# Conditioned transformer layer, then two-direction graph attention with edge-label bias

A Trainium2 kernel in raw Bass, and a series of changes to it. Each change is traced through the code, then its result is given.

One Python list, `ORDER`, fixes the sequence of dense products, takes, score units and value products, and every engine but the sync engine walks that list and emits its own stages from it. The tensor engine puts dense products in turn into three PSUM banks `ps_d`, and the scalar or vector engine takes each result out; `dense_ready`, `dense_act` and `dense_dve` count products and takes, and `wait_taken` turns a name into a count. Attention runs over 24 units, eight for the transformer layer and sixteen for the graph layer, through `ps_s`, `E0` or `E1`, `ps_t`, `PT` and `ps_y`, with one semaphore per step. The pool engine builds `ident`, the zeroed `Vz` and the zeroed `Kz` (the vector engine zeroes the first half of `Kz[0]`), the label sums and `rstd`, and in the graph layer subtracts the row maximum. The finished rows go into `out_tok`, which shares its memory with `x_tok`, and the sync engine stores them in the ranges of `ENDS`.

## The inputs

The reference program's inputs, by name, type and shape:

~~~text
x: float32 [32, 32, 128]
cond_1024: float32 [32, 128]
mask_BxSxSx11_ik0: int32 [32, 32, 32, 11]
L0_cond_w_ada: float32 [128, 768]
L0_cond_b_ada: float32 [768]
L0_cond_w_qkv: float32 [128, 384]
L0_cond_w_proj: float32 [128, 128]
L0_cond_b_proj: float32 [128]
L0_cond_w_mlp1: float32 [128, 512]
L0_cond_b_mlp1: float32 [512]
L0_cond_w_mlp2: float32 [512, 128]
L0_cond_b_mlp2: float32 [128]
L1_cond_W_self: float32 [128, 256]
L1_cond_b_self: float32 [128]
L1_cond_w_bias: float32 [11]
L1_cond_b_bias: float32 []
L1_cond_Wq: float32 [2, 128, 128]
L1_cond_bq: float32 [2, 128]
L1_cond_Wk: float32 [2, 128, 128]
L1_cond_bk: float32 [2, 128]
L1_cond_Wout: float32 [2, 16, 8, 128]
L1_cond_bout: float32 [2, 128]
~~~

## The kernel

This version passes the check below.

~~~python
from contextlib import ExitStack
import concourse.bass as bass
from concourse import mybir
ALU = mybir.AluOpType
ACT = mybir.ActivationFunctionType
F32 = mybir.dt.float32
I32 = mybir.dt.int32
AX = mybir.AxisListType
P = 128
B = 32
S = 32
QUAD = 32
HQ = 4
H4 = 4
C = 8
G = 8
UB = 4
HALVES = 2
BH = B // HALVES
UH = G // HALVES
TH = BH * S
M = 20
L = 11
NJ = 4
VW = HQ * C + HQ
LN_EPS = 1e-6
NEG = -9000000000000000.0
DIRS = 2
R_COND = 0
R_ADA = B
R_PROJ = R_ADA + 6
R_MLP1 = R_PROJ + 1
R_MLP2 = R_MLP1 + NJ
R_SELF = R_MLP2 + 1
R_Q = R_SELF + 1
R_K = R_Q + DIRS
R_OUT = R_K + DIRS
R_LABEL = R_OUT + DIRS
COLS = R_LABEL + L + 1
UNITS = [(0, 0, g) for g in range(G)]
for _h in range(HALVES):
    for _d in range(DIRS):
        UNITS += [(1, _d, _h * UH + _u) for _u in range(UH)]
N0 = G
WARM_UP = 20
ENDS = [(0, 4), (4, 7), (7, 8)]
PARTS = {"q": 4, "q1": 4, "k": 2, "k1": 2, "v": 4, "v1": 4, "x1tok": 2}
POOL_Q = [("q1", 0, 1), ("q1", 1, 0), ("q1", 1, 1)]
def kind_of(name):
    return name if isinstance(name, str) else name[0]
def parts_of(name):
    return 1 if name in POOL_Q else PARTS.get(kind_of(name), 1)
def take(name, *parts):
    masks = [("mask", (name, h4)) for h4 in range(H4)] if name in POOL_Q else []
    return [("take", (name, p)) for p in (parts or range(parts_of(name))) if p < parts_of(name)] + masks * (0 in (parts or (0,)))
def make(*names):
    return [("dense", n) for n in names]
def dense(*names):
    return [t for n in names for t in make(n) + take(n)]
def attention(first, count, fill, late={}):
    order = []
    last = first + count
    for s in range(first - 2, last):
        if first <= s + 1 < last:
            order += [("exp", s + 1)]
        if s + 2 < last:
            order += [("scores", s + 2), ("soft", (s + 2, s - 1 if s - 1 >= first else None))]
            order += [("sub", s + 2)] * (s + 2 >= N0)
        elif s - 1 >= first:
            order += [("soft", (None, s - 1))]
        if first <= s + 1 < last:
            order += [("turn", s + 1), ("copy", s + 1)]
        order += fill.get(s - first, [])
        if s >= first:
            order += [("values", s)]
        order += late.get(s - first, [])
    return order + [("soft", (None, last - 1))]
ORDER = (
    dense(("cmod", 0), ("xnT", 0)) + make(("q", 0), ("k", 0)) + take(("k", 0)) + take(("q", 0))
    + attention(0, 8, {
        -2: make(("v", 0)) + take(("v", 0), 0, 1) + [("norm1", 0)],
        -1: take(("v", 0), 2, 3) + [("norm1", 1)] + dense(("xnT", 1)),
        0: make(("q", 1), ("k", 1)) + take(("q", 1), 0, 1) + take(("k", 1), 0),
        1: take(("q", 1), 2, 3) + take(("k", 1), 1) + make(("v", 1)),
        2: take(("v", 1), 0, 1) + dense(("cmod", 1)),
        3: take(("v", 1), 2, 3) + dense("qz"),
        4: dense(("yT", 0)) + make(("proj", 0)) + take(("proj", 0)),
        5: make(("x1tok", 0)) + take(("x1tok", 0), 0),
        6: [("edges", 0)] + take(("x1tok", 0), 1) + make(("xn2T", 0)) + take(("xn2T", 0)),
        7: dense(("mlp1", 0, 0))})
    + make(("yT", 1), ("mlp1", 0, 1)) + take(("yT", 1)) + take(("mlp1", 0, 1))
    + make(("proj", 1), ("mlp1", 0, 2)) + take(("mlp1", 0, 2)) + take(("proj", 1))
    + make(("mlp1", 0, 3), ("x1tok", 1)) + take(("mlp1", 0, 3)) + take(("x1tok", 1), 0)
    + make(("mlp2", 0)) + take(("x1tok", 1), 1) + make(("xn2T", 1)) + take(("mlp2", 0)) + take(("xn2T", 1))
    + make(("rowsum", 0), ("mlp1", 1, 0)) + take(("rowsum", 0)) + take(("mlp1", 1, 0))
    + make(("self", 0), ("mlp1", 1, 1)) + take(("self", 0)) + take(("mlp1", 1, 1))
    + make(("q1", 0, 0), ("mlp1", 1, 2)) + take(("mlp1", 1, 2)) + take(("q1", 0, 0))
    + make(("k1", 0, 0), ("mlp1", 1, 3)) + take(("k1", 0, 0)) + take(("mlp1", 1, 3))
    + attention(8, 16, {
        -2: make(("v1", 0, 0), ("mlp2", 1)) + take(("v1", 0, 0), 0, 1) + take(("mlp2", 1)),
        -1: take(("v1", 0, 0), 2, 3) + make(("q1", 0, 1)) + take(("q1", 0, 1), 0) + make(("k1", 0, 1)),
        0: take(("q1", 0, 1), 1, 2) + take(("k1", 0, 1), 0),
        1: take(("q1", 0, 1), 3) + take(("k1", 0, 1), 1) + make(("v1", 0, 1)),
        2: take(("v1", 0, 1), 0, 1) + dense(("rowsum", 1)),
        3: take(("v1", 0, 1), 2, 3) + dense(("self", 1)) + make(("q1", 1, 0)),
        4: take(("q1", 1, 0), 0, 1) + make(("k1", 1, 0)) + take(("k1", 1, 0), 0),
        5: take(("k1", 1, 0), 1) + take(("q1", 1, 0), 2, 3),
        6: make(("v1", 1, 0)) + take(("v1", 1, 0), 0) + make(("q1", 1, 1)),
        7: take(("v1", 1, 0), 1, 2) + take(("q1", 1, 1), 0),
        8: take(("v1", 1, 0), 3) + take(("q1", 1, 1), 1, 2) + make(("k1", 1, 1)),
        9: take(("q1", 1, 1), 3) + take(("k1", 1, 1)),
        10: make(("v1", 1, 1)) + take(("v1", 1, 1), 0, 1),
        11: take(("v1", 1, 1), 2) + dense(("yfT", 0)),
        12: take(("v1", 1, 1), 3) + dense(("out", 0))})
    + dense(("yfT", 1), ("out", 1), ("yfT", 2), ("out", 2))
)
DENSE = [i for stage, i in ORDER if stage == "dense"]
TAKES = [i for stage, i in ORDER if stage == "take"]
ACT_PARTS = {"k": (0, 1), "v": (0, 1, 2, 3), "k1": (0, 1), "v1": (0, 1, 2, 3), "qz": (0,), "yT": (0,), "mlp1": (0,),
             "out": (0,), ("q1", 0, 0): (0, 1, 2, 3)}
ADA_CHUNKS = [(0, 2), (2, 6)]
def by_act(name, part):
    if name in POOL_Q:
        return True
    return part in ACT_PARTS.get(name, ACT_PARTS.get(kind_of(name), ()))
def last_takes(act):
    names = [name for name, part in TAKES if by_act(name, part) == act]
    return [n for i, n in enumerate(names) if n not in names[i + 1:]]
def is_last_part(name, part):
    parts = [p for n, p in TAKES if n == name and by_act(n, p) == by_act(name, part)]
    return parts[-1] == part
def program(nc, cols, x_tok, xT, adj, w_ada, w_qkv, w_rest, out):
    x_dram, xT_dram, cols_dram, adj_dram = x_tok, xT, cols, adj
    with ExitStack() as ctx:
        def sb(name, shape, dt=F32):
            return ctx.enter_context(nc.sbuf_tensor(name, shape, dt))
        def sem(name):
            return ctx.enter_context(nc.semaphore(name))
        ident = sb("ident", [P, P])
        ones = sb("ones", [P, P])
        head_mask = sb("head_mask", [P, 3, H4])
        minus_half = sb("minus_half", [P, UH])
        cols = sb("cols", [P, COLS])
        wb = cols[:, R_LABEL:R_LABEL + L]
        bb = cols[:, R_LABEL + L:COLS]
        silu_t = sb("silu_t", [P, 2, B])
        silu_c = sb("silu_c", [P, B])
        cmod = sb("cmod", [P, 6, B])
        bout_sum = sb("bout_sum", [P, 1])
        bq_masked = sb("bq_masked", [P, DIRS, H4])
        qz = sb("qz", [P, B])
        x_tok = sb("x_tok", [P, G, P])
        xn_tok = sb("xn_tok", [P, G, P])
        stats = sb("stats", [P, G, 6])
        meanvar = sb("meanvar", [P, G, 2])
        var_eps = sb("var_eps", [P, G])
        rstd = sb("rstd", [P, 2, G])
        xT = sb("xT", [P, B, S])
        xm = sb("xm", [P, B, S])
        xm2 = xm
        gated = sb("gated", [P, B, S])
        x1T = sb("x1T", [P, B, S])
        x2T = sb("x2T", [P, B, S])
        zeroed_q = sb("zeroed_q", [P, BH, S])
        selfT = sb("selfT", [P, B, S])
        hidden = sb("hidden", [P, NJ, TH])
        y_tok = sb("y_tok", [P, G, P])
        yT = sb("yT", [P, B * S])
        y_dir = [yT[:, :].rearrange("p (g f) -> p g f", f=P), y_tok[:, :, :]]
        Qm = [sb(f"Qm{d}", [P, B, H4, S]) for d in range(DIRS)]
        Kz = [sb(f"Kz{d}", [P, B, HQ, S]) for d in range(DIRS)]
        Vz = [sb(f"Vz{d}", [P, B, H4, VW]) for d in range(DIRS)]
        E0 = sb("E0", [P, 3, UB * HQ, S])
        E1 = sb("E1", [P, 3, UB * HQ, S])
        q_flat = sb("q_flat", [P, 2, BH, S])
        PT = sb("PT", [P, 2, UB, P])
        neg_max = sb("neg_max", [P, 3, UB * HQ])
        rden = sb("rden", [P, 2, H4, HQ])
        w_ada_sb = sb("w_ada_sb", [P, 6 * P])
        w_qkv_sb = sb("w_qkv_sb", [P, 3 * P])
        w_rest_sb = sb("w_rest_sb", [P, 17, P])
        w_proj_sb = w_rest_sb[:, 0, :]
        w_mlp1_sb = w_rest_sb[:, 1:1 + NJ, :]
        w_mlp2_sb = w_rest_sb[:, 5:5 + NJ, :]
        w_cols = w_rest_sb[:, 9:17, :]
        adj_i = Qm[1][:, :, :, :].rearrange("p b h s -> p (b h s)")[:, 0:G * S * L].bitcast(I32)\
            .rearrange("p (g r) -> p g r", g=G)
        adj_f = sb("adj_f", [P, G, S, L])
        label_sum = sb("label_sum", [P, G, S])
        label_bias = sb("label_bias", [P, G, S])
        masked = sb("masked", [P, G, S])
        bias_dir = sb("bias_dir", [P, DIRS, G, S])
        bias_rep = sb("bias_rep", [P, DIRS, B, M])
        bias_dram = nc.dram_tensor("bias_dram", (S, DIRS, B, M), F32, kind="Internal").ap()
        out_tok = x_tok
        outT = x1T
        rT = gated
        W_SELF_X, W_SELF_Q, W_Q, W_K, W_OUT = 0, 1, 2, 4, 6
        def bank(name):
            return ctx.enter_context(nc.psum_tensor(name, [P, 512], F32))
        ps_s = [bank(f"ps_s{i}") for i in range(2)]
        ps_t = bank("ps_t")
        ps_y = [bank(f"ps_y{i}") for i in range(2)]
        ps_d = [bank(f"ps_d{i}") for i in range(3)]
        ld = {n: sem("ld_" + n) for n in ("cols", "x0", "x1", "ada", "qkv", "xT", "adj", "rest")}
        stored = sem("stored")
        ident_ready = sem("ident_ready")
        consts_ready = sem("consts_ready")
        kz_ready = sem("kz_ready")
        kz1_ready = sem("kz1_ready")
        vz_ready = [sem(f"vz_ready{d}") for d in range(DIRS)]
        dense_ready = sem("dense_ready")
        dense_act = sem("dense_act")
        dense_dve = sem("dense_dve")
        scores_ready = sem("scores_ready")
        scores_read = sem("scores_read")
        shifted = sem("shifted")
        exp_ready = sem("exp_ready")
        max_ready = sem("max_ready")
        rden_ready = sem("rden_ready")
        q_masked = sem("q_masked")
        masks_ready = sem("masks_ready")
        turned = sem("turned")
        pt_ready = sem("pt_ready")
        values_ready = sem("values_ready")
        y_ready = sem("y_ready")
        own = sem("own")
        var_ready = sem("var_ready")
        rstd_ready = sem("rstd_ready")
        xn_ready = sem("xn_ready")
        x1_ready = sem("x1_ready")
        x2_ready = sem("x2_ready")
        silu_e = sem("silu_e")
        silu_ready = sem("silu_ready")
        ysum_ready = sem("ysum_ready")
        outT_ready = sem("outT_ready")
        adj_ready = sem("adj_ready")
        labels_ready = sem("labels_ready")
        pool_own = sem("pool_own")
        bias_ready = sem("bias_ready")
        bias_out = sem("bias_out")
        bias_spread = sem("bias_spread")
        def wait_taken(engine, name):
            for sem_taken, act in ((dense_act, True), (dense_dve, False)):
                names = last_takes(act)
                if name in names:
                    engine.wait_ge(sem_taken, names.index(name) + 1)
        def psum_of(name):
            return ps_d[DENSE.index(name) % len(ps_d)]
        block = ctx.enter_context(nc.Block())
        @block.sync
        def _(sp):
            sp.dma_start(cols[:, :], cols_dram).then_inc(ld["cols"], 16)
            sp.dma_start(w_ada_sb[:, :], w_ada).then_inc(ld["ada"], 16)
            sp.dma_start(w_qkv_sb[:, :], w_qkv).then_inc(ld["qkv"], 16)
            sp.dma_start(adj_i[:, :, :], adj_dram).then_inc(ld["adj"], 16)
            sp.dma_start(w_rest_sb[:, :, :], w_rest.rearrange("p (j o) -> p j o", o=P)).then_inc(ld["rest"], 16)
            sp.wait_ge(bias_ready, 2)
            for b in range(UB):
                sp.dma_start(bias_dram[:, :, b:B:UB, :], bias_dir[QUAD * b:QUAD * b + QUAD, :, :, 0:M])\
                  .then_inc(bias_out, 16)
            sp.wait_ge(bias_out, 16 * UB)
            for h4 in range(H4):
                sp.dma_start(bias_rep[QUAD * h4:QUAD * h4 + QUAD, :, :, :], bias_dram).then_inc(bias_spread, 16)
            o_v = out.rearrange("(g b) s f -> (b s) g f", b=UB)
            for e, (g0, g1) in enumerate(ENDS):
                wait_taken(sp, ("out", e))
                sp.dma_start(o_v[:, g0:g1, :], out_tok[:, g0:g1, :]).then_inc(stored, 16)
            sp.wait_ge(stored, 16 * len(ENDS))
        @block.gpsimd
        def _(pool):
            pool.memset(ident[:, :], 0.0).then_inc(pool_own, 1)
            pool.wait_ge(pool_own, 1)
            pool.affine_select(out=ident[:, :], in_=ident[:, :], compare_op=ALU.not_equal, fill=1.0, base=0,
                               pattern=[[-1, P]], channel_multiplier=1).then_inc(ident_ready, 1)
            pool.memset(minus_half[:, :], -0.5).then_inc(pool_own, 1)
            def ones_block(d, bs):
                for hq in range(HQ):
                    pool.memset(Vz[d][QUAD * hq:QUAD * hq + QUAD, bs, :, HQ * C + hq], 1.0).then_inc(vz_ready[d], 1)
            def rstd_of(layer, h):
                pool.wait_ge(var_ready, HALVES * layer + h + 1)
                pool.tensor_tensor(rstd[:, layer, h * UH:(h + 1) * UH], var_eps[:, h * UH:(h + 1) * UH],
                                   minus_half[:, :], ALU.pow).then_inc(rstd_ready, 1)
            pool.memset(Vz[0][:, 0:BH, :, :], 0.0).then_inc(pool_own, 1)
            pool.wait_ge(pool_own, 3)
            rstd_of(0, 0)
            pool.wait_ge(rstd_ready, 1)
            ones_block(0, slice(0, BH))
            pool.wait_ge(vz_ready[0], HQ)
            pool.memset(Kz[0][:, BH:B, :, :], 0.0).then_inc(kz_ready, 1)
            rstd_of(0, 1)
            pool.memset(Vz[0][:, BH:B, :, :], 0.0).then_inc(pool_own, 1)
            pool.wait_ge(pool_own, 4)
            pool.wait_ge(rstd_ready, 2)
            ones_block(0, slice(BH, B))
            pool.wait_ge(vz_ready[0], HALVES * HQ)
            pool.memset(E1[:, :, :, M:S], 0.0)
            pool.memset(ones[:, :], 1.0).then_inc(consts_ready, 1)
            own_n = 4
            pool.wait_ge(adj_ready, 1)
            for l in range(1, L):
                a = adj_f[:, :, :, 0] if l == 1 else label_sum[:, :, :]
                if l > 1:
                    pool.wait_ge(pool_own, own_n)
                pool.tensor_tensor(label_sum[:, :, :], a, adj_f[:, :, :, l], ALU.add).then_inc(pool_own, 1)
                own_n += 1
            pool.wait_ge(ld["cols"], 16)
            pool.wait_ge(pool_own, own_n)
            for g in range(0, G, 2):
                flat = adj_f[:, g:g + 2, :, :].rearrange("p g j l -> p (g j) l")
                pool.tensor_tensor(flat, flat, wb.unsqueeze(1).broadcast_to([P, 2 * S, L]), ALU.mult).then_inc(pool_own, 1)
                own_n += 1
            for l in range(1, L):
                a = adj_f[:, :, :, 0] if l == 1 else label_bias[:, :, :]
                pool.wait_ge(pool_own, own_n)
                ins = pool.tensor_tensor(label_bias[:, :, :], a, adj_f[:, :, :, l], ALU.add)
                if l == L - 1:
                    ins.then_inc(labels_ready, 1)
                else:
                    ins.then_inc(pool_own, 1)
                own_n += l < L - 1
            rstd_of(1, 0)
            pool.memset(Kz[1][:, :, :, :], 0.0).then_inc(kz1_ready, 1)
            pool.memset(Vz[1][:, :, :, :], 0.0).then_inc(pool_own, 1)
            own_n += 1
            pool.wait_ge(pool_own, own_n)
            ones_block(1, slice(0, B))
            pool.wait_ge(vz_ready[1], HQ)
            rstd_of(1, 1)
            for stage, i in ORDER:
                if stage == "sub":
                    pool.wait_ge(max_ready, i + 1)
                    e, nm = E1[:, i % 3, :, 0:M], neg_max[:, i % 3, :]
                    pool.tensor_tensor(e, e, nm.unsqueeze(2).broadcast_to([P, UB * HQ, M]), ALU.add).then_inc(shifted, 1)
                elif stage == "mask":
                    (_, h, d), h4 = i
                    wait_taken(pool, i[0])
                    pool.wait_ge(masks_ready, 1)
                    pool.tensor_tensor(Qm[d][:, h * BH:(h + 1) * BH, h4, :], q_flat[:, POOL_Q.index(i[0]) % 2, :, :],
                                       head_mask[:, 1, h4:h4 + 1].unsqueeze(2).broadcast_to([P, BH, S]), ALU.mult)\
                        .then_inc(q_masked, 1)
        @block.tensor
        def _(pe):
            def turn4(ps, src, count=4):
                for i in range(count):
                    ins = pe.transpose(ps[:, i * P:(i + 1) * P], src(i), ident[:, :])
                return ins
            def dense_product(name):
                ps = psum_of(name)
                k = DENSE.index(name)
                if k >= len(ps_d):
                    wait_taken(pe, DENSE[k - len(ps_d)])
                kind, h = (name, 0) if isinstance(name, str) else name[0:2]
                bs = slice(h * BH, (h + 1) * BH)
                if kind == "cmod":
                    pe.wait_ge(ld["ada"], 16)
                    pe.wait_ge(silu_ready, 1)
                    for j in range(*ADA_CHUNKS[h]):
                        ins = pe.matmul(ps[:, j * B:(j + 1) * B], w_ada_sb[:, j * P:(j + 1) * P], silu_c[:, :],
                                        start=True, stop=True)
                    return ins
                if kind == "xnT":
                    if h == 0:
                        pe.wait_ge(ident_ready, 1)
                    pe.wait_ge(xn_ready, h + 1)
                    return turn4(ps, lambda i: xn_tok[:, h * UH + i, :])
                if kind == "q":
                    pe.wait_ge(ld["qkv"], 16)
                    wait_taken(pe, ("xnT", h))
                    return pe.matmul(ps[:, :], w_qkv_sb[:, P:2 * P], xm[:, bs, :], start=True, stop=True)
                if kind == "k":
                    return pe.matmul(ps[:, :], w_qkv_sb[:, 0:P], xm[:, bs, :], start=True, stop=True)
                if kind == "v":
                    for u in range(UH):
                        b0 = (h * UH + u) * UB
                        ins = pe.matmul(ps[:, u * P:(u + 1) * P], xm[:, b0:b0 + UB, :], w_qkv_sb[:, 2 * P:3 * P],
                                        start=True, stop=True)
                    return ins
                if kind == "qz":
                    pe.wait_ge(ld["rest"], 16)
                    return pe.matmul(ps[:, 0:B], w_cols[:, W_SELF_Q, :], cols[:, R_COND:R_COND + B], start=True, stop=True)
                if kind == "yT":
                    pe.wait_ge(y_ready, (h + 1) * UH)
                    return turn4(ps, lambda i: y_tok[:, h * UH + i, :])
                if kind == "proj":
                    pe.wait_ge(ld["rest"], 16)
                    wait_taken(pe, ("yT", h))
                    return pe.matmul(ps[:, :], w_proj_sb, yT[:, h * TH:(h + 1) * TH], start=True, stop=True)
                if kind == "x1tok":
                    pe.wait_ge(x1_ready, h + 1)
                    return turn4(ps, lambda i: x1T[:, h * BH + i * UB:h * BH + (i + 1) * UB, :])
                if kind == "xn2T":
                    wait_taken(pe, ("x1tok", h))
                    return turn4(ps, lambda i: xn_tok[:, h * UH + i, :])
                if kind == "mlp1":
                    j = name[2]
                    if j == 0:
                        wait_taken(pe, ("xn2T", h))
                    return pe.matmul(ps[:, :], w_mlp1_sb[:, j, :], xm2[:, bs, :], start=True, stop=True)
                if kind == "mlp2":
                    for j in range(NJ):
                        wait_taken(pe, ("mlp1", h, j))
                        ins = pe.matmul(ps[:, :], w_mlp2_sb[:, j, :], hidden[:, j, :], start=(j == 0), stop=(j == NJ - 1))
                    return ins
                if kind == "rowsum":
                    pe.wait_ge(consts_ready, 1)
                    pe.wait_ge(x2_ready, h + 1)
                    return pe.matmul(ps[:, :], ones[:, :], x2T[:, bs, :], start=True, stop=True)
                if kind == "self":
                    return pe.matmul(ps[:, :], w_cols[:, W_SELF_X, :], x2T[:, bs, :], start=True, stop=True)
                if kind == "q1":
                    wait_taken(pe, ("self", h))
                    return pe.matmul(ps[:, :], w_cols[:, W_Q + name[2], :], selfT[:, bs, :], start=True, stop=True)
                if kind == "k1":
                    return pe.matmul(ps[:, 0:BH * M], w_cols[:, W_K + name[2], :], selfT[:, bs, 0:M], start=True, stop=True)
                if kind == "v1":
                    for u in range(UH):
                        b0 = (h * UH + u) * UB
                        ins = pe.matmul(ps[:, u * P:(u + 1) * P], selfT[:, b0:b0 + UB, :],
                                        w_cols[:, W_OUT + name[2], :], start=True, stop=True)
                    return ins
                if kind == "yfT":
                    g0, g1 = ENDS[h]
                    pe.wait_ge(ysum_ready, h + 1)
                    return turn4(ps, lambda i: y_dir[0][:, g0 + i, :], g1 - g0)
                assert kind == "out"
                g0, g1 = ENDS[h]
                pe.wait_ge(outT_ready, h + 1)
                return turn4(ps, lambda i: outT[:, (g0 + i) * UB:(g0 + i + 1) * UB, :], g1 - g0)
            pe.wait_ge(ident_ready, 1)
            for _ in range(WARM_UP):
                pe.transpose(ps_y[0][:, 0:P], ident[:, :], ident[:, :])
            for stage, i in ORDER:
                if stage == "dense":
                    dense_product(i).then_inc(dense_ready, 1)
                elif stage == "scores":
                    layer, d, g = UNITS[i]
                    h = g // UH
                    for name in ("q", "k") if layer == 0 else ("q1", "k1"):
                        wait_taken(pe, (name, h) + (d,) * layer)
                    if ("q1", h, d) in POOL_Q and layer:
                        pe.wait_ge(q_masked, H4 * POOL_Q.index(("q1", h, d)) + H4)
                    if i >= 2:
                        pe.wait_ge(*((scores_read, i - 1 - N0) if UNITS[i - 2][0] else (shifted, i - 1)))
                    nk = M if layer else S
                    for b in range(UB):
                        ins = pe.matmul(ps_s[i % 2][:, b * P:b * P + HQ * nk], Qm[d][:, g * UB + b, :, :],
                                        Kz[d][:, g * UB + b, :, 0:nk], start=True, stop=True)
                    ins.then_inc(scores_ready, 1)
                elif stage == "turn":
                    layer, d, g = UNITS[i]
                    pe.wait_ge(exp_ready, i + 1)
                    if i >= 1:
                        pe.wait_ge(pt_ready, i)
                    E = E1 if layer else E0
                    for b in range(UB):
                        ins = pe.transpose(ps_t[:, b * P:(b + 1) * P], E[:, i % 3, b * HQ:(b + 1) * HQ, :],
                                           ident[:, :])
                    ins.then_inc(turned, 1)
                elif stage == "values":
                    layer, d, g = UNITS[i]
                    pe.wait_ge(pt_ready, i + 1)
                    wait_taken(pe, (("v1", g // UH, d) if layer else ("v", g // UH)))
                    if i >= 2:
                        pe.wait_ge(y_ready, i - 1)
                    for h4 in range(H4):
                        for b in range(UB):
                            ins = pe.matmul(ps_y[i % 2][QUAD * b:QUAD * b + QUAD, h4 * VW:(h4 + 1) * VW],
                                            PT[:, i % 2, b, h4 * S:(h4 + 1) * S], Vz[d][:, g * UB + b, h4, :],
                                            start=True, stop=True)
                    ins.then_inc(values_ready, 1)
        @block.scalar
        def _(act):
            act.dma_start(x_tok[:, 0:UH, :], x_dram[:, 0:UH, :]).then_inc(ld["x0"], 16)
            act.dma_start(x_tok[:, UH:G, :], x_dram[:, UH:G, :]).then_inc(ld["x1"], 16)
            act.dma_start(xT[:, :, :], xT_dram.rearrange("p (b s) -> p b s", s=S)).then_inc(ld["xT"], 16)
            act.wait_ge(ld["cols"], 16)
            act.activation(silu_t[:, 0, :], cols[:, R_COND:R_COND + B], ACT.Exp, scale=-1.0).then_inc(silu_e, 1)
            def take_part(name, part):
                ps = psum_of(name)
                act.wait_ge(dense_ready, DENSE.index(name) + 1)
                kind, h = (name, 0) if isinstance(name, str) else name[0:2]
                bs = slice(h * BH, (h + 1) * BH)
                if kind == "k":
                    act.wait_ge(kz_ready, h + 1)
                    for hq in (2 * part, 2 * part + 1):
                        q = slice(QUAD * hq, QUAD * hq + QUAD)
                        ins = act.activation(Kz[0][q, bs, hq, :], ps[q, :].rearrange("p (b k) -> p b k", k=S), ACT.Copy)
                    return ins
                if kind == "k1":
                    d = name[2]
                    if d == 1 and h == 0:
                        act.wait_ge(kz1_ready, 1)
                    for hq in (2 * part, 2 * part + 1):
                        q = slice(QUAD * hq, QUAD * hq + QUAD)
                        ins = act.activation(Kz[d][q, bs, hq, 0:M], ps[q, 0:BH * M].rearrange("p (b k) -> p b k", k=M),
                                             ACT.Identity, bias=cols[q, R_K + d:R_K + d + 1])
                    return ins
                if kind in ("v", "v1"):
                    d = name[2] if kind == "v1" else 0
                    nk = M if kind == "v1" else S
                    act.wait_ge(vz_ready[d], HQ * ((h + 1) if kind == "v" else 1 if d else HALVES))
                    for b in (part,):
                        for hq in range(HQ):
                            src = ps[QUAD * b:QUAD * b + nk, :].rearrange("p (u q h c) -> p u q h c", u=UH, q=HQ, h=H4)
                            ins = act.activation(
                                Vz[d][QUAD * hq:QUAD * hq + nk, h * BH + b:(h + 1) * BH:UB, :, hq * C:(hq + 1) * C],
                                src[:, :, hq, :, :], ACT.Copy)
                    return ins
                if kind == "qz":
                    return act.activation(qz[:, :], ps[:, 0:B], ACT.Copy)
                if kind == "yT":
                    return act.activation(yT[:, h * TH:(h + 1) * TH], ps[:, :], ACT.Copy)
                if kind == "mlp1":
                    j = name[2]
                    return act.activation(hidden[:, j, :], ps[:, :], ACT.Gelu_apprx_tanh,
                                          bias=cols[:, R_MLP1 + j:R_MLP1 + j + 1])
                if kind == "q":
                    act.wait_ge(masks_ready, 1)
                    return act.activation(Qm[0][:, bs, part, :], ps[:, :].rearrange("p (b q) -> p b q", q=S), ACT.Copy,
                                          scale=head_mask[:, 0, part:part + 1])
                if name in POOL_Q:
                    n = POOL_Q.index(name)
                    if n >= 2:
                        act.wait_ge(q_masked, H4 * (n - 1))
                    return act.activation(q_flat[:, n % 2, :, :], ps[:, :].rearrange("p (b q) -> p b q", q=S),
                                          ACT.Identity, bias=cols[:, R_Q + name[2]:R_Q + name[2] + 1])
                if kind == "q1":
                    d, h4 = name[2], part
                    act.wait_ge(masks_ready, 2)
                    return act.activation(Qm[d][:, bs, h4, :], ps[:, :].rearrange("p (b q) -> p b q", q=S),
                                          ACT.Identity, scale=head_mask[:, 1, h4:h4 + 1],
                                          bias=bq_masked[:, d, h4:h4 + 1])
                assert kind == "out"
                g0, g1 = ENDS[h]
                return act.activation(out_tok[:, g0:g1, :], ps[:, 0:(g1 - g0) * P].rearrange("p (u f) -> p u f", f=P),
                                      ACT.Copy)
            act.wait_ge(ld["adj"], 16)
            act.activation(adj_f[:, :, :, :].rearrange("p g j l -> p g (j l)"), adj_i[:, :, :], ACT.Copy)\
               .then_inc(adj_ready, 1)
            for stage, i in ORDER:
                if stage == "take" and by_act(*i):
                    ins = take_part(*i)
                    if is_last_part(*i):
                        ins.then_inc(dense_act, 1)
                elif stage == "exp":
                    E, nk = (E1, M) if UNITS[i][0] else (E0, S)
                    act.wait_ge(shifted, i + 1)
                    act.activation(E[:, i % 3, :, 0:nk], E[:, i % 3, :, 0:nk], ACT.Exp).then_inc(exp_ready, 1)
                elif stage == "copy":
                    act.wait_ge(turned, i + 1)
                    if i >= 2:
                        act.wait_ge(values_ready, i - 1)
                    act.activation(PT[:, i % 2, :, :], ps_t[:, :].rearrange("p (b t) -> p b t", t=P), ACT.Copy)\
                       .then_inc(pt_ready, 1)
        @block.vector
        def _(dve):
            count = [0]
            def wait_own(ins):
                count[0] += 1
                ins.then_inc(own, 1)
                dve.wait_ge(own, count[0])
            def norm_stats(layer, h, src):
                gs = slice(h * UH, (h + 1) * UH)
                for i in range(UH):
                    ins = dve.bn_stats(stats[:, h * UH + i, :], src(i))
                wait_own(ins)
                for i in range(UH):
                    ins = dve.bn_aggr(meanvar[:, h * UH + i, :], stats[:, h * UH + i, :])
                wait_own(ins)
                dve.tensor_scalar(var_eps[:, gs], meanvar[:, gs, 1], LN_EPS, None, ALU.add).then_inc(var_ready, 1)
            def norm_apply(layer, h, src):
                dve.wait_ge(rstd_ready, HALVES * layer + h + 1)
                for i in range(UH):
                    g = h * UH + i
                    ins = dve.tensor_scalar(xn_tok[:, g, :], src(i), meanvar[:, g, 0:1], rstd[:, layer, g:g + 1],
                                            ALU.subtract, ALU.mult)
                return ins
            def modulate(dst, ps, shift, scale, bs):
                wait_own(dve.tensor_tensor(dst[:, bs, :], ps[:, :].rearrange("p (b s) -> p b s", s=S),
                                           cmod[:, scale, bs].unsqueeze(2).broadcast_to([P, BH, S]), ALU.mult))
                return dve.tensor_tensor(dst[:, bs, :], dst[:, bs, :],
                                         cmod[:, shift, bs].unsqueeze(2).broadcast_to([P, BH, S]), ALU.add)
            def gated_residual(dst, ps, bias, gate, res, bs):
                ins = dve.scalar_tensor_tensor(out=gated[:, bs, :], in0=ps[:, :].rearrange("p (b s) -> p b s", s=S),
                                               scalar=cols[:, bias:bias + 1],
                                               in1=cmod[:, gate, bs].unsqueeze(2).broadcast_to([P, BH, S]),
                                               op0=ALU.add, op1=ALU.mult)
                ins.then_inc(dense_dve, 1)
                dve.wait_ge(dense_dve, dve_taken[0] + 1)
                return dve.tensor_tensor(dst[:, bs, :], gated[:, bs, :], res[:, bs, :], ALU.add)
            dve_taken = [0]
            def silu():
                dve.wait_ge(silu_e, 1)
                wait_own(dve.tensor_scalar(silu_t[:, 1, :], silu_t[:, 0, :], 1.0, None, ALU.add))
                wait_own(dve.reciprocal(silu_t[:, 0, :], silu_t[:, 1, :]))
                dve.tensor_tensor(silu_c[:, :], silu_t[:, 0, :], cols[:, R_COND:R_COND + B], ALU.mult)\
                   .then_inc(silu_ready, 1)
                for j in (1, 4):
                    ins = dve.tensor_scalar(cols[:, R_ADA + j:R_ADA + j + 1], cols[:, R_ADA + j:R_ADA + j + 1], 1.0,
                                            None, ALU.add)
                wait_own(ins)
            def graph_biases():
                dve.tensor_tensor(bout_sum[:, :], cols[:, R_OUT:R_OUT + 1], cols[:, R_OUT + 1:R_OUT + 2], ALU.add)
                for d in range(DIRS):
                    ins = dve.tensor_scalar(bq_masked[:, d, :], head_mask[:, 1, :], cols[:, R_Q + d:R_Q + d + 1], None,
                                            ALU.mult)
                ins.then_inc(masks_ready, 1)
            def head_masks():
                dve.wait_ge(ident_ready, 1)
                wait_own(dve.tensor_reduce(head_mask[:, 2, :], ident[:, :].rearrange("p (q h c) -> p h q c", q=HQ, h=H4),
                                           AX.XY, ALU.add))
                dve.tensor_scalar(head_mask[:, 1, :], head_mask[:, 2, :], C ** -0.5, None, ALU.mult)
                dve.tensor_scalar(head_mask[:, 0, :], head_mask[:, 2, :], 1.0 / C, None, ALU.mult)\
                   .then_inc(masks_ready, 1)
                dve.wait_ge(masks_ready, 1)
            def edge_bias():
                dve.wait_ge(labels_ready, 1)
                wait_own(dve.tensor_scalar(masked[:, :, :], label_sum[:, :, :], 0.0, NEG, ALU.is_le, ALU.mult))
                dve.scalar_tensor_tensor(out=bias_dir[:, 0, :, :], in0=label_bias[:, :, :], scalar=bb[:, 0:1],
                                         in1=masked[:, :, :], op0=ALU.add, op1=ALU.add).then_inc(bias_ready, 1)
                dve.wait_ge(bias_ready, 1)
                dve.transpose(bias_dir[:, 1, :, :], bias_dir[:, 0, :, :]).then_inc(bias_ready, 1)
            def take_part(name, part):
                ps = psum_of(name)
                dve.wait_ge(dense_ready, DENSE.index(name) + 1)
                kind, h = (name, 0) if isinstance(name, str) else name[0:2]
                bs = slice(h * BH, (h + 1) * BH)
                ps_bs = ps[:, :].rearrange("p (b s) -> p b s", s=S)
                if kind == "cmod":
                    j0, j1 = ADA_CHUNKS[h]
                    dve.tensor_tensor(cmod[:, j0:j1, :], ps[:, j0 * B:j1 * B].rearrange("p (j b) -> p j b", b=B),
                                      cols[:, R_ADA + j0:R_ADA + j1].unsqueeze(2).broadcast_to([P, j1 - j0, B]), ALU.add)\
                       .then_inc(dense_dve, 1)
                    dve.wait_ge(dense_dve, dve_taken[0] + 1)
                elif kind == "xnT":
                    modulate(xm, ps, 0, 1, bs).then_inc(dense_dve, 1)
                elif kind == "q":
                    ins = dve.tensor_scalar(Qm[0][:, bs, part, :], ps_bs, head_mask[:, 0, part:part + 1], None, ALU.mult)
                    if is_last_part(name, part):
                        ins.then_inc(dense_dve, 1)
                elif kind == "proj":
                    if h == 0:
                        dve.wait_ge(ld["xT"], 16)
                    gated_residual(x1T, ps, R_PROJ, 2, xT, bs).then_inc(x1_ready, 1)
                elif kind == "x1tok":
                    if part == 0:
                        norm_stats(1, h, lambda i: ps[:, i * P:(i + 1) * P])
                    else:
                        norm_apply(1, h, lambda i: ps[:, i * P:(i + 1) * P]).then_inc(dense_dve, 1)
                elif kind == "xn2T":
                    modulate(xm2, ps, 3, 4, bs).then_inc(dense_dve, 1)
                elif kind == "mlp2":
                    dve.wait_ge(x1_ready, h + 1)
                    gated_residual(x2T, ps, R_MLP2, 5, x1T, bs).then_inc(x2_ready, 1)
                elif kind == "rowsum":
                    wait_taken(dve, "qz")
                    dve.scalar_tensor_tensor(out=zeroed_q[:, :, :], in0=ps_bs, scalar=0.0,
                                             in1=qz[:, bs].unsqueeze(2).broadcast_to([P, BH, S]),
                                             op0=ALU.not_equal, op1=ALU.mult).then_inc(dense_dve, 1)
                    dve.wait_ge(dense_dve, dve_taken[0] + 1)
                elif kind == "self":
                    dve.scalar_tensor_tensor(out=selfT[:, bs, :], in0=ps_bs, scalar=cols[:, R_SELF:R_SELF + 1],
                                             in1=zeroed_q[:, :, :], op0=ALU.add, op1=ALU.add).then_inc(dense_dve, 1)
                elif kind in ("k", "k1"):
                    d, nk = (0, S) if kind == "k" else (name[2], M)
                    if kind == "k":
                        dve.wait_ge(kz_ready, h + 1)
                    elif d == 1:
                        dve.wait_ge(kz1_ready, 1)
                    for hq in (2 * part, 2 * part + 1):
                        qs = slice(QUAD * hq, QUAD * hq + QUAD)
                        src, dst = ps[qs, 0:BH * nk].rearrange("p (b k) -> p b k", k=nk), Kz[d][qs, bs, hq, 0:nk]
                        if kind == "k":
                            ins = dve.tensor_copy(dst, src)
                        else:
                            ins = dve.tensor_scalar(dst, src, cols[qs, R_K + d:R_K + d + 1], None, ALU.add)
                    if is_last_part(name, part):
                        ins.then_inc(dense_dve, 1)
                elif kind == "q1":
                    d = name[2]
                    ins = dve.tensor_scalar(Qm[d][:, bs, part, :], ps_bs, cols[:, R_Q + d:R_Q + d + 1],
                                            head_mask[:, 1, part:part + 1], ALU.add, ALU.mult)
                    if is_last_part(name, part):
                        ins.then_inc(dense_dve, 1)
                else:
                    assert kind == "yfT"
                    g0, g1 = ENDS[h]
                    bs = slice(g0 * UB, g1 * UB)
                    ps_bs = ps_bs[:, 0:(g1 - g0) * UB, :]
                    dve.scalar_tensor_tensor(out=rT[:, bs, :], in0=ps_bs, scalar=bout_sum[:, 0:1], in1=selfT[:, bs, :],
                                             op0=ALU.add, op1=ALU.add).then_inc(dense_dve, 1)
                    dve.wait_ge(dense_dve, dve_taken[0] + 1)
                    dve.scalar_tensor_tensor(out=outT[:, bs, :], in0=rT[:, bs, :], scalar=0.0, in1=x2T[:, bs, :],
                                             op0=ALU.max, op1=ALU.add).then_inc(outT_ready, 1)
                if is_last_part(name, part):
                    dve_taken[0] += 1
            def softmax_steps(n, m):
                if n is not None:
                    layer, d, g = UNITS[n]
                    nm = neg_max[:, n % 3, :]
                    dve.wait_ge(scores_ready, n + 1)
                    if n >= 3:
                        dve.wait_ge(turned, n - 2)
                    if layer:
                        if n == N0:
                            dve.wait_ge(bias_spread, 16 * H4)
                        e = sc = E1[:, n % 3, :, 0:M]
                        dve.tensor_tensor(e.rearrange("p (b q) k -> p b q k", b=UB),
                                          ps_s[n % 2][:, :].rearrange("p (b r) -> p b r", b=UB)[:, :, 0:HQ * M]
                                          .rearrange("p b (q k) -> p b q k", k=M),
                                          bias_rep[:, d, g * UB:(g + 1) * UB, :].unsqueeze(2)
                                          .broadcast_to([P, UB, HQ, M]), ALU.add).then_inc(scores_read, 1)
                    else:
                        e = E0[:, n % 3, :, :]
                        sc = ps_s[n % 2][:, :].rearrange("p (j k) -> p j k", k=S)
                        dve.tensor_reduce(nm, sc, AX.X, ALU.max, negate=True).then_inc(max_ready, 1)
                if m is not None:
                    dve.wait_ge(values_ready, m + 1)
                    yv = ps_y[m % 2][:, 0:H4 * VW].rearrange("p (h w) -> p h w", w=VW)
                    dve.reciprocal(rden[:, m % 2, :, :], yv[:, :, HQ * C:VW]).then_inc(rden_ready, 1)
                if n is not None and layer:
                    dve.wait_ge(scores_read, n + 1 - N0)
                    dve.tensor_reduce(nm, sc, AX.X, ALU.max, negate=True).then_inc(max_ready, 1)
                if m is not None:
                    m_layer, m_d, m_g = UNITS[m]
                    dst = y_dir[m_d][:, m_g, :] if m_layer else y_tok[:, m_g, :]
                    dve.wait_ge(rden_ready, m + 1)
                    dve.tensor_tensor(dst.rearrange("p (q h c) -> p h q c", q=HQ, h=H4),
                                      yv[:, :, 0:HQ * C].rearrange("p h (q c) -> p h q c", c=C),
                                      rden[:, m % 2, :, :].unsqueeze(3).broadcast_to([P, H4, HQ, C]), ALU.mult)\
                       .then_inc(y_ready, 1)
                if n is not None and not layer:
                    dve.wait_ge(max_ready, n + 1)
                    dve.tensor_tensor(e, sc, nm.unsqueeze(2).broadcast_to([P, UB * HQ, sc.shape[2]]), ALU.add)\
                       .then_inc(shifted, 1)
                if m is not None and m_layer and m_d == 1 and m_g + 1 in [g1 for g0, g1 in ENDS]:
                    gs = slice(*[ends for ends in ENDS if ends[1] == m_g + 1][0])
                    dve.wait_ge(y_ready, m + 1)
                    dve.tensor_tensor(y_dir[0][:, gs, :], y_dir[0][:, gs, :], y_dir[1][:, gs, :], ALU.add)\
                       .then_inc(ysum_ready, 1)
            dve.memset(Kz[0][:, 0:BH, :, :], 0.0).then_inc(kz_ready, 1)
            dve.wait_ge(ld["x0"], 16)
            norm_stats(0, 0, lambda i: x_tok[:, i, :])
            silu()
            norm_apply(0, 0, lambda i: x_tok[:, i, :]).then_inc(xn_ready, 1)
            head_masks()
            for stage, i in ORDER:
                if stage == "take" and not by_act(*i):
                    take_part(*i)
                elif stage == "norm1":
                    if i == 0:
                        dve.wait_ge(ld["x1"], 16)
                        norm_stats(0, 1, lambda i: x_tok[:, UH + i, :])
                        graph_biases()
                    else:
                        norm_apply(0, 1, lambda i: x_tok[:, UH + i, :]).then_inc(xn_ready, 1)
                elif stage == "edges":
                    edge_bias()
                elif stage == "soft":
                    softmax_steps(*i)
def kernel(**inputs):
    import numpy as np
    import concourse.bacc as bacc
    from concourse.bass_utils import run_bass_kernel_spmd
    a = {name: np.asarray(value) for name, value in inputs.items()}
    vectors = [a["cond_1024"]] + [a[n].reshape(-1, P) for n in (
        "L0_cond_b_ada", "L0_cond_b_proj", "L0_cond_b_mlp1", "L0_cond_b_mlp2", "L1_cond_b_self", "L1_cond_bq",
        "L1_cond_bk", "L1_cond_bout")]
    cols = np.concatenate([np.concatenate(vectors).T, np.broadcast_to(a["L1_cond_w_bias"], (P, L)),
                           np.broadcast_to(a["L1_cond_b_bias"], (P, 1))], axis=1)
    x = a["x"]
    w_graph = [a["L1_cond_W_self"].T.reshape(2, P, P)] + [
        a[n].reshape(DIRS, P, P).transpose(0, 2, 1) for n in ("L1_cond_Wq", "L1_cond_Wk", "L1_cond_Wout")]
    arrays = {
        "cols": cols,
        "x_tok": x.reshape(G, UB * S, P).transpose(1, 0, 2),
        "xT": x.reshape(B * S, P).T,
        "adj": a["mask_BxSxSx11_ik0"].reshape(G, UB * S, S * L).transpose(1, 0, 2),
        "w_ada": a["L0_cond_w_ada"],
        "w_qkv": a["L0_cond_w_qkv"],
        "w_rest": np.concatenate([a["L0_cond_w_proj"], a["L0_cond_w_mlp1"],
                                  a["L0_cond_w_mlp2"].reshape(NJ, P, P).transpose(1, 0, 2).reshape(P, NJ * P)]
                                 + [w for ws in w_graph for w in ws], axis=1),
    }
    arrays = {name: np.ascontiguousarray(value) for name, value in arrays.items()}
    nc = bacc.Bacc("TRN2", target_bir_lowering=False, num_devices=1)
    ins = {name: nc.dram_tensor("in_" + name, value.shape, mybir.dt.from_np(value.dtype), kind="ExternalInput").ap()
           for name, value in arrays.items()}
    out = nc.dram_tensor("out_0", (B, S, P), F32, kind="ExternalOutput").ap()
    program(nc, out=out, **ins)
    r = run_bass_kernel_spmd(nc, [{"in_" + name: value for name, value in arrays.items()}], core_ids=[0])
    return r.results[0]["out_0"]
~~~

## The check

Each version is built for the chip and then run in the instruction-level simulator with its race detector on. The run must end, and the outputs must be finite and agree with the reference within bounds. A version can fail by a data race (a PSUM bank conflict among them), a semaphore race, a deadlock, NaN or inf, wrong values, a read of memory that it has not written, or a refusal by the build. The simulator fills memory that was never written with NaN and refuses most reads of bytes that still belong to an earlier tile.

## Change 1, to the kernel above

~~~diff
--- before.py
+++ after.py
@@ -112,7 +112,7 @@
         10: make(("v1", 1, 1)) + take(("v1", 1, 1), 0, 1),
         11: take(("v1", 1, 1), 2) + dense(("yfT", 0)),
         12: take(("v1", 1, 1), 3) + dense(("out", 0))})
-    + dense(("yfT", 1), ("out", 1), ("yfT", 2), ("out", 2))
+    + dense(("yfT", 1), ("out", 1))
 )
 DENSE = [i for stage, i in ORDER if stage == "dense"]
 TAKES = [i for stage, i in ORDER if stage == "take"]
~~~

This change drops `("yfT", 2)` and `("out", 2)` from the end of `ORDER` and leaves `ENDS` and every engine's program as they were. Two things are to be checked: whether each store of `out_tok` in the sync engine's loop over `ENDS` waits for a take that wrote the groups it sends, and whether every `wait_ge` on `dense_ready`, `dense_act` and `dense_dve` matches the shortened `DENSE` and `TAKES`.

`ENDS` holds three ranges, so the sync loop makes three stores: groups 0 to 3, 4 to 6, and 7. `wait_taken(sp, ("out", e))` looks the name up in two lists built from `TAKES`, and emits no wait where neither holds it. `("out", 0)` and `("out", 1)` are in the scalar engine's list, and their takes write `out_tok[:, 0:4, :]` and `out_tok[:, 4:7, :]`. `("out", 2)` is in neither, so the third store goes out with no wait of its own and no take has written its range. Since `out_tok = x_tok`, group 7 still holds what the load of `x_tok[:, UH:G, :]` put there, and output batches 28 to 31 receive the raw `x`.

The dense counts hold. `DENSE` falls from 51 names to 49, and the two lost were the last. Each remaining name keeps its index, its bank and its place in `last_takes`, and the waits for the lost ones are gone too. The third store still raises `stored` to 48, so the program ends normally with an eighth of the output wrong.

Verdict: it gives wrong values.

Result: the version gave wrong values.

~~~text
output 0 (32, 32, 128): relative error 3.402e-01 (under 2e-2 is asked for); farthest at (28, 8, 40): -0.5726619958877563 for 21.66092872619629
~~~

## Change 2, to the kernel above

~~~diff
--- before.py
+++ after.py
@@ -42,10 +42,12 @@
     for _d in range(DIRS):
         UNITS += [(1, _d, _h * UH + _u) for _u in range(UH)]
 N0 = G
-WARM_UP = 20
+POOL_SUBS = range(N0, N0 + 15)
+LABEL_STEPS = 4
+STARTS = [(0, 2), (2, 4), (4, 8)]
 ENDS = [(0, 4), (4, 7), (7, 8)]
 PARTS = {"q": 4, "q1": 4, "k": 2, "k1": 2, "v": 4, "v1": 4, "x1tok": 2}
-POOL_Q = [("q1", 0, 1), ("q1", 1, 0), ("q1", 1, 1)]
+POOL_Q = []
 def kind_of(name):
     return name if isinstance(name, str) else name[0]
 def parts_of(name):
@@ -65,7 +67,7 @@
             order += [("exp", s + 1)]
         if s + 2 < last:
             order += [("scores", s + 2), ("soft", (s + 2, s - 1 if s - 1 >= first else None))]
-            order += [("sub", s + 2)] * (s + 2 >= N0)
+            order += [("sub", s + 2)] * (s + 2 in POOL_SUBS)
         elif s - 1 >= first:
             order += [("soft", (None, s - 1))]
         if first <= s + 1 < last:
@@ -77,9 +79,10 @@
     return order + [("soft", (None, last - 1))]
 ORDER = (
     dense(("cmod", 0), ("xnT", 0)) + make(("q", 0), ("k", 0)) + take(("k", 0)) + take(("q", 0))
+    + [("norm1", (1, 0)), ("norm1", (1, 1))] + [("labels", i) for i in range(LABEL_STEPS)] + dense(("xnT", 1)) + make(("q", 1), ("k", 1)) + take(("k", 1)) + take(("q", 1))
     + attention(0, 8, {
-        -2: make(("v", 0)) + take(("v", 0), 0, 1) + [("norm1", 0)],
-        -1: take(("v", 0), 2, 3) + [("norm1", 1)] + dense(("xnT", 1)),
+        -2: make(("v", 0)) + take(("v", 0), 0, 1) + [("norm1", (2, 0))],
+        -1: take(("v", 0), 2, 3) + [("norm1", (2, 1))] + dense(("xnT", 1)),
         0: make(("q", 1), ("k", 1)) + take(("q", 1), 0, 1) + take(("k", 1), 0),
         1: take(("q", 1), 2, 3) + take(("k", 1), 1) + make(("v", 1)),
         2: take(("v", 1), 0, 1) + dense(("cmod", 1)),
@@ -112,7 +115,7 @@
         10: make(("v1", 1, 1)) + take(("v1", 1, 1), 0, 1),
         11: take(("v1", 1, 1), 2) + dense(("yfT", 0)),
         12: take(("v1", 1, 1), 3) + dense(("out", 0))})
-    + dense(("yfT", 1), ("out", 1), ("yfT", 2), ("out", 2))
+    + dense(("yfT", 1), ("out", 1))
 )
 DENSE = [i for stage, i in ORDER if stage == "dense"]
 TAKES = [i for stage, i in ORDER if stage == "take"]
@@ -263,10 +266,10 @@
             for h4 in range(H4):
                 sp.dma_start(bias_rep[QUAD * h4:QUAD * h4 + QUAD, :, :, :], bias_dram).then_inc(bias_spread, 16)
             o_v = out.rearrange("(g b) s f -> (b s) g f", b=UB)
-            for e, (g0, g1) in enumerate(ENDS):
-                wait_taken(sp, ("out", e))
-                sp.dma_start(o_v[:, g0:g1, :], out_tok[:, g0:g1, :]).then_inc(stored, 16)
-            sp.wait_ge(stored, 16 * len(ENDS))
+            for h in range(HALVES):
+                wait_taken(sp, ("out", h))
+                sp.dma_start(o_v[:, h * UH:(h + 1) * UH, :], out_tok[:, h * UH:(h + 1) * UH, :]).then_inc(stored, 16)
+            sp.wait_ge(stored, 16 * HALVES)
         @block.gpsimd
         def _(pool):
             pool.memset(ident[:, :], 0.0).then_inc(pool_own, 1)
@@ -341,8 +344,8 @@
                         .then_inc(q_masked, 1)
         @block.tensor
         def _(pe):
-            def turn4(ps, src, count=4):
-                for i in range(count):
+            def turn4(ps, src):
+                for i in range(4):
                     ins = pe.transpose(ps[:, i * P:(i + 1) * P], src(i), ident[:, :])
                 return ins
             def dense_product(name):
@@ -420,16 +423,11 @@
                                         w_cols[:, W_OUT + name[2], :], start=True, stop=True)
                     return ins
                 if kind == "yfT":
-                    g0, g1 = ENDS[h]
                     pe.wait_ge(ysum_ready, h + 1)
-                    return turn4(ps, lambda i: y_dir[0][:, g0 + i, :], g1 - g0)
+                    return turn4(ps, lambda i: y_dir[0][:, h * UH + i, :])
                 assert kind == "out"
-                g0, g1 = ENDS[h]
                 pe.wait_ge(outT_ready, h + 1)
-                return turn4(ps, lambda i: outT[:, (g0 + i) * UB:(g0 + i + 1) * UB, :], g1 - g0)
-            pe.wait_ge(ident_ready, 1)
-            for _ in range(WARM_UP):
-                pe.transpose(ps_y[0][:, 0:P], ident[:, :], ident[:, :])
+                return turn4(ps, lambda i: outT[:, h * BH + i * UB:h * BH + (i + 1) * UB, :])
             for stage, i in ORDER:
                 if stage == "dense":
                     dense_product(i).then_inc(dense_ready, 1)
@@ -532,8 +530,7 @@
                                           ACT.Identity, scale=head_mask[:, 1, h4:h4 + 1],
                                           bias=bq_masked[:, d, h4:h4 + 1])
                 assert kind == "out"
-                g0, g1 = ENDS[h]
-                return act.activation(out_tok[:, g0:g1, :], ps[:, 0:(g1 - g0) * P].rearrange("p (u f) -> p u f", f=P),
+                return act.activation(out_tok[:, h * UH:(h + 1) * UH, :], ps[:, :].rearrange("p (u f) -> p u f", f=P),
                                       ACT.Copy)
             act.wait_ge(ld["adj"], 16)
             act.activation(adj_f[:, :, :, :].rearrange("p g j l -> p g (j l)"), adj_i[:, :, :], ACT.Copy)\
@@ -685,9 +682,6 @@
                         ins.then_inc(dense_dve, 1)
                 else:
                     assert kind == "yfT"
-                    g0, g1 = ENDS[h]
-                    bs = slice(g0 * UB, g1 * UB)
-                    ps_bs = ps_bs[:, 0:(g1 - g0) * UB, :]
                     dve.scalar_tensor_tensor(out=rT[:, bs, :], in0=ps_bs, scalar=bout_sum[:, 0:1], in1=selfT[:, bs, :],
                                              op0=ALU.add, op1=ALU.add).then_inc(dense_dve, 1)
                     dve.wait_ge(dense_dve, dve_taken[0] + 1)
@@ -734,8 +728,8 @@
                     dve.wait_ge(max_ready, n + 1)
                     dve.tensor_tensor(e, sc, nm.unsqueeze(2).broadcast_to([P, UB * HQ, sc.shape[2]]), ALU.add)\
                        .then_inc(shifted, 1)
-                if m is not None and m_layer and m_d == 1 and m_g + 1 in [g1 for g0, g1 in ENDS]:
-                    gs = slice(*[ends for ends in ENDS if ends[1] == m_g + 1][0])
+                if m is not None and m_layer and m_d == 1 and m_g % UH == UH - 1:
+                    gs = slice(m_g + 1 - UH, m_g + 1)
                     dve.wait_ge(y_ready, m + 1)
                     dve.tensor_tensor(y_dir[0][:, gs, :], y_dir[0][:, gs, :], y_dir[1][:, gs, :], ALU.add)\
                        .then_inc(ysum_ready, 1)
~~~

This change returns the output to halves, drops the warm-up, empties `POOL_Q`, adds `POOL_SUBS`, `LABEL_STEPS` and `STARTS`, and puts new `norm1`, `labels` and dense entries into `ORDER`. Two things are to be checked: whether `shifted` gets an increment for every unit whose `exp` waits on it, and whether the `norm1` entries lead the vector program to raise `var_ready` before it waits on `rstd_ready`.

`shifted` rises in two lines: in `softmax_steps` under `not layer`, once for each of units 0 to 7, and in the pool's `sub` stage, which `POOL_SUBS` limits to units 8 to 22. That makes 8 + 15 = 23 increments, while the `exp` of unit 23 waits for 24. This wait can never end, but it lies in the second `attention` call. The first `norm1` entries stand before either call and are met first.

Under `norm1` the vector program tests `if i == 0:`. The entries are now `(1, 0)`, `(1, 1)`, `(2, 0)` and `(2, 1)`, so all take the `else` branch into `norm_apply(0, 1, ...)`, and `norm_stats(0, 1, ...)` is never issued.

After the takes of `("q", 0)`, `norm_apply` waits for `rstd_ready` 2. `rstd_of(0, 0)` gives 1; the second comes from `rstd_of(0, 1)`, which waits for `var_ready` 2. `norm_stats(0, 0, ...)` gives 1, and the next raise, in `x1tok`, sits behind the vector engine's own wait. Vector and pool wait for each other; the tensor engine stops at `xn_ready` 2 for `("xnT", 1)`.

Verdict: it deadlocks.

Result: the version deadlocked.

~~~text
DeadlockException: Deadlock detected!
simulate(): machine quiescent with 27 timeline(s) still parked — deadlock:
  core 0 I-1189: parked on SemWait { wait: SyncWait { sync_type: semaphore, id: 115, ant_name: Some("dense_ready"), wait_mode: sem_ge_imm, wait_value: Some(7), wait_reg: None }, receive_overhead_ns: 4 }
  core 0 I-1581: parked on SemWait { wait: SyncWait { sync_type: semaphore, id: 132, ant_name: Some("rstd_ready"), wait_mode: sem_ge_imm, wait_value: Some(2), wait_reg: None }, receive_overhead_ns: 7 }
  core 0 I-1582: parked on DeviceAcquire { device: Engine { engine: DVE, component: WAIT_STAGE }, role: OTHER, parts: DeviceParts { mask: 65535, mode: 0 } }
  core 0 I-1583: parked on DeviceAcquire { device: Engine { engine: DVE, component: WAIT_STAGE }, role: OTHER, parts: DeviceParts { mask: 65535, mode: 0 } }
[cut]
~~~

## Change 3, to the kernel above

~~~diff
--- before.py
+++ after.py
@@ -42,8 +42,6 @@
     for _d in range(DIRS):
         UNITS += [(1, _d, _h * UH + _u) for _u in range(UH)]
 N0 = G
-WARM_UP = 20
-ENDS = [(0, 4), (4, 7), (7, 8)]
 PARTS = {"q": 4, "q1": 4, "k": 2, "k1": 2, "v": 4, "v1": 4, "x1tok": 2}
 POOL_Q = [("q1", 0, 1), ("q1", 1, 0), ("q1", 1, 1)]
 def kind_of(name):
@@ -112,7 +110,7 @@
         10: make(("v1", 1, 1)) + take(("v1", 1, 1), 0, 1),
         11: take(("v1", 1, 1), 2) + dense(("yfT", 0)),
         12: take(("v1", 1, 1), 3) + dense(("out", 0))})
-    + dense(("yfT", 1), ("out", 1), ("yfT", 2), ("out", 2))
+    + dense(("yfT", 1), ("out", 1))
 )
 DENSE = [i for stage, i in ORDER if stage == "dense"]
 TAKES = [i for stage, i in ORDER if stage == "take"]
@@ -263,10 +261,10 @@
             for h4 in range(H4):
                 sp.dma_start(bias_rep[QUAD * h4:QUAD * h4 + QUAD, :, :, :], bias_dram).then_inc(bias_spread, 16)
             o_v = out.rearrange("(g b) s f -> (b s) g f", b=UB)
-            for e, (g0, g1) in enumerate(ENDS):
-                wait_taken(sp, ("out", e))
-                sp.dma_start(o_v[:, g0:g1, :], out_tok[:, g0:g1, :]).then_inc(stored, 16)
-            sp.wait_ge(stored, 16 * len(ENDS))
+            for h in range(HALVES):
+                wait_taken(sp, ("out", h))
+                sp.dma_start(o_v[:, h * UH:(h + 1) * UH, :], out_tok[:, h * UH:(h + 1) * UH, :]).then_inc(stored, 16)
+            sp.wait_ge(stored, 16 * HALVES)
         @block.gpsimd
         def _(pool):
             pool.memset(ident[:, :], 0.0).then_inc(pool_own, 1)
@@ -341,8 +339,8 @@
                         .then_inc(q_masked, 1)
         @block.tensor
         def _(pe):
-            def turn4(ps, src, count=4):
-                for i in range(count):
+            def turn4(ps, src):
+                for i in range(4):
                     ins = pe.transpose(ps[:, i * P:(i + 1) * P], src(i), ident[:, :])
                 return ins
             def dense_product(name):
@@ -420,16 +418,11 @@
                                         w_cols[:, W_OUT + name[2], :], start=True, stop=True)
                     return ins
                 if kind == "yfT":
-                    g0, g1 = ENDS[h]
                     pe.wait_ge(ysum_ready, h + 1)
-                    return turn4(ps, lambda i: y_dir[0][:, g0 + i, :], g1 - g0)
+                    return turn4(ps, lambda i: y_dir[0][:, h * UH + i, :])
                 assert kind == "out"
-                g0, g1 = ENDS[h]
                 pe.wait_ge(outT_ready, h + 1)
-                return turn4(ps, lambda i: outT[:, (g0 + i) * UB:(g0 + i + 1) * UB, :], g1 - g0)
-            pe.wait_ge(ident_ready, 1)
-            for _ in range(WARM_UP):
-                pe.transpose(ps_y[0][:, 0:P], ident[:, :], ident[:, :])
+                return turn4(ps, lambda i: outT[:, h * BH + i * UB:h * BH + (i + 1) * UB, :])
             for stage, i in ORDER:
                 if stage == "dense":
                     dense_product(i).then_inc(dense_ready, 1)
@@ -532,8 +525,7 @@
                                           ACT.Identity, scale=head_mask[:, 1, h4:h4 + 1],
                                           bias=bq_masked[:, d, h4:h4 + 1])
                 assert kind == "out"
-                g0, g1 = ENDS[h]
-                return act.activation(out_tok[:, g0:g1, :], ps[:, 0:(g1 - g0) * P].rearrange("p (u f) -> p u f", f=P),
+                return act.activation(out_tok[:, h * UH:(h + 1) * UH, :], ps[:, :].rearrange("p (u f) -> p u f", f=P),
                                       ACT.Copy)
             act.wait_ge(ld["adj"], 16)
             act.activation(adj_f[:, :, :, :].rearrange("p g j l -> p g (j l)"), adj_i[:, :, :], ACT.Copy)\
@@ -685,9 +677,6 @@
                         ins.then_inc(dense_dve, 1)
                 else:
                     assert kind == "yfT"
-                    g0, g1 = ENDS[h]
-                    bs = slice(g0 * UB, g1 * UB)
-                    ps_bs = ps_bs[:, 0:(g1 - g0) * UB, :]
                     dve.scalar_tensor_tensor(out=rT[:, bs, :], in0=ps_bs, scalar=bout_sum[:, 0:1], in1=selfT[:, bs, :],
                                              op0=ALU.add, op1=ALU.add).then_inc(dense_dve, 1)
                     dve.wait_ge(dense_dve, dve_taken[0] + 1)
@@ -734,8 +723,8 @@
                     dve.wait_ge(max_ready, n + 1)
                     dve.tensor_tensor(e, sc, nm.unsqueeze(2).broadcast_to([P, UB * HQ, sc.shape[2]]), ALU.add)\
                        .then_inc(shifted, 1)
-                if m is not None and m_layer and m_d == 1 and m_g + 1 in [g1 for g0, g1 in ENDS]:
-                    gs = slice(*[ends for ends in ENDS if ends[1] == m_g + 1][0])
+                if m is not None and m_layer and m_d == 1 and m_g % UH == UH - 1:
+                    gs = slice(m_g + 1 - UH, m_g + 1)
                     dve.wait_ge(y_ready, m + 1)
                     dve.tensor_tensor(y_dir[0][:, gs, :], y_dir[0][:, gs, :], y_dir[1][:, gs, :], ALU.add)\
                        .then_inc(ysum_ready, 1)
~~~

This change finishes the output in two halves instead of the three `ENDS` ranges and removes the tensor engine's warm-up transposes along with their wait on `ident_ready`. Two things are to be checked: whether the tensor engine still waits on `ident_ready` before its first read of `ident`, and whether `ysum_ready` reaches `h + 1` only after all four groups of that half are summed in `y_dir[0]`.

The tensor engine's first two entries of `ORDER` are `("cmod", 0)` and `("xnT", 0)`. The first multiplies `w_ada_sb` by `silu_c` and reads no `ident`. The second runs `pe.wait_ge(ident_ready, 1)` under `h == 0`, and `ident_ready` is raised once, by the pool's `affine_select`, the last write of `ident`. Every later transpose follows that wait in the same program, so each reads a finished `ident`.

In `UNITS`, direction 1 of the two halves is units 12 to 15 and 20 to 23, so `m_g % UH == UH - 1` holds at `m` 15 and 23, with `gs` 0:4 and 4:8. `y_ready` gets one increment per unit, and `dve.wait_ge(y_ready, m + 1)` needs all 16 or all 24 raised so far. Both directions of the half are then written, and the one add over four groups raises `ysum_ready` to 1, then 2.

`yfT` waits for `h + 1` and turns groups `h * UH` to `h * UH + 3`, filling 512 columns. `bs`, the `out` take and the store use the same half, and two stores bring `stored` to 32.

Verdict: it passes the check.

Result: the version passed the check.
